# A change to a kernel

A Trainium2 kernel in raw Bass. Each change is traced through the code before it is run; then its result is given, and at the end why.

## The inputs

From the reference program:

~~~python
kernel_name = 'mk_flamingo_gated_d1_seqx_r2_279a30'
~~~

The reference program's inputs, by name, type and shape:

~~~text
x: float32 [8, 512, 512]
ctx_1024: float32 [8, 512, 512]
mask_SxS2_bk1: bool [512, 512]
g_xattn: float32 [1]
g_ffn: float32 [1]
L0_xattn_q_w: float32 [512, 512]
L0_xattn_q_b: float32 [512]
L0_xattn_k_w: float32 [512, 512]
L0_xattn_k_b: float32 [512]
L0_xattn_v_w: float32 [512, 512]
L0_xattn_v_b: float32 [512]
L0_xattn_o_w: float32 [512, 512]
L0_xattn_o_b: float32 [512]
L0_ffn_W_r: float32 [512, 512]
L0_ffn_W_k: float32 [512, 512]
L0_ffn_W_v: float32 [512, 512]
L0_ffn_mu_r: float32 [512]
L0_ffn_mu_k: float32 [512]
~~~

## The kernel

This version passes the check below. Parts that the changes do not touch are left out, as marked.

~~~python
from contextlib import ExitStack
import concourse.bass as bass
from concourse import mybir
F32 = mybir.dt.float32
F32R = mybir.dt.float32r
BF16 = mybir.dt.bfloat16
U8 = mybir.dt.uint8
I32 = mybir.dt.int32
ALU = mybir.AluOpType
ACT = mybir.ActivationFunctionType
P = 128
B, S, D = 8, 512, 512
NH, HD = 16, 32
CH = D // P
TT = S // P
GH = P // HD
GROUPS = NH // GH
# ... lines 18 to 25 left out
def parts(kind, n, *steps):
    return {step: [(kind, n, part, len(steps))] for part, step in enumerate(steps)}
# ... lines 28 to 33 left out
def out_side(pe_side, lag):
    table = [{} for _ in range(GROUPS)]
    for c in range(GROUPS):
        for step, items in pe_side[c].items():
            for kind, n, part, of in items:
                if part == of - 1:
# ... lines 40 to 66 left out
HEAD = 1
DMA_HEAD = 16
BANDS = 3
UNIT = 256
UM = UNIT // P
# ... lines 72 to 79 left out
def build(nc, x, ctxT, mask, g_xattn, g_ffn, wq, bq, wk, bk, wv, bv, wo, bo, wr, wkk, wvv, mur, muk, ident_d, xT_d, out,
# ... lines 81 to 84 left out
    def sem(name):
        return keep.enter_context(nc.semaphore(name))
    def sb(stack, name, shape, dt=F32):
        return stack.enter_context(nc.sbuf_tensor(name, shape, dt))
    with keep:
        banks = [keep.enter_context(nc.psum_tensor(f"bank{i}", [P, 512], F32)) for i in range(8)]
        ident = sb(keep, "ident", [P, P])
        gates = sb(keep, "gates", [P, 2])
        tg = sb(keep, "tg", [P, 2])
# ... lines 94 to 98 left out
        bv_row = sb(keep, "bv_row", [P, D])
        tgbo = sb(keep, "tgbo", [P, D])
# ... lines 101 to 105 left out
        w1_hi = [sb(stage1, f"w{n}_hi", [P, CH, D], F32R) for n in "qkv"]
        w1_lo = [sb(stage1, f"w{n}_lo", [P, CH, D], F32R) for n in "qkv"]
        act_hi = [sb(stage1, f"{n}T_hi", [P, CH, S], F32R) for n in ("x", "c")]
        act_lo = [sb(stage1, f"{n}T_lo", [P, CH, S], F32R) for n in ("x", "c")]
        x_rows = sb(stage1, "x_rows", [P, TT, D])
        cT_raw = sb(stage1, "cT_raw", [P, CH, S])
        qk_hi = [sb(stage1, f"{n}_hi", [P, S], F32R) for n in "qk"]
        qk_lo = [sb(stage1, f"{n}_lo", [P, S], F32R) for n in "qk"]
        stack = [[sb(stage1, f"{n}_stack{s}", [3 * HD, GH, S], F32R) for n in "qk"] for s in range(2)]
        v_sb = sb(stage1, "v_sb", [P, TT, D])
        pT = sb(stage1, "pT", [P, GH, TT, S])
        neg_s = sb(stage1, "neg_s", [P, SM_RING, S])
        probs = sb(stage1, "probs", [P, P_RING, S])
        mask_big = sb(stage1, "mask_big", [P, TT, S], BF16)
# ... lines 120 to 122 left out
        rden_bc = sb(stage1, "rden_bc", [P, S])
        ctx_sb = sb(stage1, "ctx_sb", [P, 2, S])
# ... lines 125 to 131 left out
        mask_u8 = probs[:].rearrange("p r k -> p (r k)").bitcast(U8)[:, 0:TT * S].rearrange("p (t k) -> p t k", t=TT)
# ... lines 133 to 135 left out
        def pair(name):
            return [sb(stage2, f"{name}_{part}", [P, CH, UNIT], F32R) for part in ("hi", "lo")]
        w2o_hi, w2k_hi, w2v_hi = [sb(stage2, f"w2{n}_hi", [P, CH, D], F32R) for n in "okv"]
        w2o_lo, w2k_lo, w2v_lo = [sb(stage2, f"w2{n}_lo", [P, CH, D], F32R) for n in "okv"]
        c_raw = halves("c_raw", CH, UNIT)
        w2r_hi = sb(stage2, "w2r_hi", [P, CH, D], F32R)
        c_hi, c_lo = pair("c")
        with ExitStack() as landing:
            w2r_raw = sb(landing, "w2r_raw", [P, CH, D])
        w2r_lo = sb(stage2, "w2r_lo", [P, CH, D], F32R)
        w2_hi, w2_lo = (w2o_hi, w2k_hi, w2r_hi, w2v_hi), (w2o_lo, w2k_lo, w2r_lo, w2v_lo)
        w2_raw = halves("w2_raw", CH, D)
        x_in = halves("x_in", UM, D)
        x1 = [w2_raw[1][:, h * UM:(h + 1) * UM, :] for h in range(2)]
        xh = sb(stage2, "xh", [P, UM, D])
        xT_first = sb(stage2, "xT_first", [P, CH, 1 + UNIT])
        diff = sb(stage2, "diff", [P, CH, UNIT])
        mix_k = sb(stage2, "mix_k", [P, CH, UNIT])
        mix_k_hi, mix_k_lo = pair("mix_k")
        mix_r = sb(stage2, "mix_r", [P, CH, UNIT])
        mix_r_hi, mix_r_lo = pair("mix_r")
        mix, mix_hi, mix_lo = (mix_k, mix_r), (mix_k_hi, mix_r_hi), (mix_k_lo, mix_r_lo)
        xT = (xT_first, sb(stage2, "xT_second", [P, CH, 1 + UNIT]))
        relu = sb(stage2, "relu", [P, UM, D])
        kact = sb(stage2, "kact", [P, UM, D])
        kact_hi = sb(stage2, "kact_hi", [P, CH, UNIT], F32R)
        kact_lo = sb(stage2, "kact_lo", [P, CH, UNIT], F32R)
        recept = sb(stage2, "recept", [P, UM, D])
        o_sb = sb(stage2, "o_sb", [P, 2, UM, D])
# ... lines 165 to 169 left out
        k_bank, r_bank, v_bank = banks[0:2], banks[2:4], (banks[4], banks[7])
# ... lines 171 to 184 left out
        part_st = [[sem(f"{n}_{part}_st") for part in ("hi", "lo")] for n in "qk"]
        stacked = [sem(f"{n}_stacked") for n in "qk"]
        copied = [[sem(f"{n}_copied_head{j}") for j in range(GH)] for n in "qk"]
        rows1_ld, rings_set, root_first = sem("rows1_ld"), sem("rings_set"), sem("root_first")
        second_mm, second_hi, second_lo = ([sem(f"{n}_second_{what}") for n in "qk"] for what in ("mm", "hi", "lo"))
        pv_mm = sem("pv_mm")
        s_mm, s_min, p_exp, p_tr = sem("s_mm"), sem("s_min"), sem("p_exp"), sem("p_tr")
        pt_out = [sem("pt_out_even"), sem("pt_out_odd")]
        rden_ready, rden_st, rden_ld, ctx_done = sem("rden_ready"), sem("rden_st"), sem("rden_ld"), sem("ctx_done")
        ctx_st = [sem("ctx_st0"), sem("ctx_st1")]
        w2_ld, w2r_ld = [sem("w2_ld0"), sem("w2_ld1")], sem("w2r_ld")
        o_last = [sem("o_last0"), sem("o_last1")]
        w2_hi_done, w2_lo_done = ([sem(f"w2_{what}_done{n}") for n in range(4)] for what in ("hi", "lo"))
        c2_ld, x2_ld = [sem("c2_ld0"), sem("c2_ld1")], [sem("x2_ld0"), sem("x2_ld1")]
        c2_hi, c2_lo, xb_done = sem("c2_hi"), sem("c2_lo"), sem("xb_done")
        o_mm, x1_done, bn2_done, mv2_done = sem("o_mm"), sem("x1_done"), sem("bn2_done"), sem("mv2_done")
        root_chain2, xh_done, t_mm, xT_done, carry_done = (
            sem("root_chain2"), sem("xh_done"), sem("t_mm"), sem("xT_done"), sem("carry_done"))
        diff_done, mix_done, mixhi_done, mixlo_done = sem("diff_done"), [sem("mixk"), sem("mixr")], [
            sem("mixk_hi"), sem("mixr_hi")], [sem("mixk_lo"), sem("mixr_lo")]
        k_mm, r_mm, v_mm = sem("k_mm"), sem("r_mm"), sem("v_mm")
        relu_done, kact_done, kacthi_done, kactlo_done, recept_done = (
            sem("relu_done"), sem("kact_done"), sem("kacthi_done"), sem("kactlo_done"), sem("recept_done"))
        y_done, o_done = sem("y_done"), sem("o_done")
        out_st = [sem("out_st0"), sem("out_st1")]
        def number(b, item, kinds):
            at = 0 if b is None else b + 1
            before = sum(len([i for i in order if i[0] in kinds]) for order in ORDERS[:at])
            return before + [i for i in ORDERS[at] if i[0] in kinds].index(item)
        def side_no(b, item):
            return number(b, item, "CTKQVR")
        def side_bank_of(b, item):
            if (b, item) == (None, ("V", 0)):
                return first_v_bank
            if item in T_ITEMS:
                return turn_bank[item[1]]
            if (b, item) == (B - 1, ("R", GROUPS - 1)):
                return r_bank[0]
            return side_bank[side_no(b, item) % SIDE_BANKS]
        o_bank = [side_bank_of(B - 1, item) for item in (("V", GROUPS - 1), ("R", GROUPS - 2))]
        def mm_no(b, item):
            return number(b, item, "TKQVR")
        def hi_no(b, item):
            return number(b, item, "CTKQ")
        def done(number):
            return number + 1 + SIDE_BANKS
        def listed(table, b, c, step):
# ... lines 232 to 237 stand in the diff
            return b * (GROUPS * TILES) + (c * TILES + i)
        def where(c, i):
            c, i = c + i // TILES, i % TILES
            return c % 2, i // TT, i % TT
        def blocks(bank):
            return bank[:].rearrange("p (a t) -> p a t", a=TT)
        CHAIN, CHAIN_FIRST = 3 + 4 * NEWTON, 3 + 3 * NEWTON
        block = keep.enter_context(nc.Block())
        @block.sync
        def _(sp):
            def load_x(t):
                sp.dma_start(x_rows[:, t, :], x[bass.ds(t * P, P), :]).then_inc(x_ld[t], 16)
            def load_ctx(b):
                if b == 1:
                    sp.wait_ge(bn_done, 2 * TT)
                if b > 1:
                    sp.wait_ge(ct_lo, (b - 1) * CH)
                sp.dma_start(cT_raw[:], ctxT[bass.ds(b * D, D), :].rearrange("(a p) t -> p a t", p=P)).then_inc(c_ld, 16)
            def load_w(n, w):
                sp.dma_start(pT[:, n, :, :], w.rearrange("(a p) e -> p a e", p=P)).then_inc(w_ld[n], 16)
            for t in range(TT):
                load_x(t)
            sp.dma_start(ident[:], ident_d).then_inc(ident_ld, 16)
            load_w(1, wk)
            load_ctx(0)
            for t, a in ((bq_col, bq), (bk_col, bk)):
                sp.dma_start(t[:], a).then_inc(bias_ld, 16)
            load_w(0, wq)
            load_w(2, wv)
            sp.dma_start(mask_u8, mask.rearrange("(t p) k -> p t k", p=P)).then_inc(mask_ld, 16)
            sp.dma_start(bv_row[:], bv.to_broadcast([P, D])).then_inc(bv_ld, 16)
            for t, a in ((mur_col, mur), (muk_col, muk)):
                sp.dma_start(t[:], a).then_inc(small_ld, 16)
            sp.dma_start(gates[:, 0:1], g_xattn.to_broadcast([P, 1])).then_inc(small_ld, 16)
            sp.dma_start(gates[:, 1:2], g_ffn.to_broadcast([P, 1])).then_inc(small_ld, 16)
            sp.dma_start(tgbo[:], bo.to_broadcast([P, D])).then_inc(small_ld, 16)
            def copy_rows(which, j, bands, source):
                for band in bands:
                    sp.dma_start(stack[0][which][HD * band:HD * (band + 1), j, :].bitcast(F32),
                                 source[which][HD * j:HD * (j + 1), :].bitcast(F32)).then_inc(copied[which][j], 16)
            sp.wait_ge(side_done, done(side_no(None, ("C", CH - 1))))
            sp.dma_start(cT_raw[:], x[bass.ds(S, S), :].rearrange("(p t) c -> p t c", t=TT)).then_inc(rows1_ld, 16)
            sp.wait_ge(side_done, done(side_no(None, ("K", 0))))
            for j in range(GH):
                copy_rows(1, j, (0, 2), qk_hi)
# ... lines 283 to 300 left out
            def load_bands(g, kind):
                which = "QK".index(kind)
                sp.wait_ge(s_mm, (g - 1) * TILES + HEAD)
                for part in range(2):
                    sp.wait_ge(part_st[which][part], g * 16)
                    for band in range(BANDS):
                        if ((0, 0, 1), (0, 1, 0))[which][band] == part:
                            sp.dma_start(stack[g % 2][which][HD * band:HD * (band + 1), :, :].bitcast(F32),
                                         qk_dram[g, which, part].rearrange("(j d) t -> d j t", j=GH)).then_inc(
                                             stacked[which], 16)
            def load_turned(b, h):
                sp.dma_start(c_raw[h][:], ctx_dram[bass.ds(b * D, D), :].rearrange("(a p) t -> p a t", p=P)[
                    :, :, h * UNIT:(h + 1) * UNIT]).then_inc(c2_ld[h], 16)
            def load_rows(b, h):
                sp.dma_start(x_in[h][:], x[bass.ds(b * S + h * UNIT, UNIT), :].rearrange(
# ... lines 316 to 324 left out
            def load_first_xT(a):
                sp.wait_ge(side_done, done(side_no(None, ("T", TT - 1))))
                sp.dma_start(x_rows[:, 2 + a, :], xT_d[bass.ds(D + a * P, P), :]).then_inc(xT_ld[a], 16)
            def spread_first_rows():
# ... lines 329 to 332 left out
                sp.dma_start(x_rows[:, 0:2, :].rearrange("p k t -> p (k t)"),
                             mr_dram[1:2, :].to_broadcast([P, 2 * S])).then_inc(mr_ld, 16)
            def store_context(b, c):
                sp.wait_ge(ctx_done, b * GROUPS + c + 1)
                sp.dma_start(ctx_dram[bass.ds(b * D + c * P, P), :], ctx_sb[:, c % 2, :]).then_inc(ctx_st[c % 2], 16)
# ... lines 338 to 341 left out
            def spread_rden(g):
                sp.wait_ge(rden_st, (g + 1) * 16)
                sp.wait_ge(ctx_done, g)
                for j in range(GH):
                    sp.dma_start(rden_bc[j * HD:(j + 1) * HD, :],
                                 rden_dram[g:g + 1, j * S:(j + 1) * S].to_broadcast([HD, S])).then_inc(rden_ld, 16)
            def batch(b):
                more = not is_last(b)
                for c in range(GROUPS):
# ... lines 351 to 356 left out
                    if c == 3 and more:
# ... lines 358 to 368 left out
                    elif more:
# ... lines 370 to 377 left out
                    if c == 1 and not more:
# ... lines 379 to 381 left out
                    if c == 2 and not more:
                        load_w2r()
                    if g:
                        store_context(*previous)
                    if c == 0 and more:
                        load_ctx(b + 1)
                    if c == 0 and b == 0:
                        for a in range(2):
                            load_first_xT(a)
                        spread_first_rows()
                    if c == 1:
                        store(b, "K", 3)
                    if c == 2 and more:
                        store(b, "Q", 4)
                    if c == 3 and more:
                        store(b, "K", 5)
                    if c == 0 and not more:
                        sp.wait_ge(x_lo, (B - 1) * CH)
                        sp.wait_ge(ct_lo, (B - 1) * CH)
                        load_w2(0)
                        load_w2(1)
                    if c == 1 and not more:
                        for which in range(2):
                            for part in range(2):
                                sp.wait_ge(part_st[which][part], (B * GROUPS - 1) * 16)
                        load_rows(0, 0)
                        load_rows(0, 1)
            for b in range(B):
                batch(b)
            sp.wait_ge(ctx_st[0], 16 * 2 * B + DMA_HEAD)
            sp.wait_ge(ctx_st[1], 16 * (2 * B - 1) + DMA_HEAD)
            store_rden(B - 1, GROUPS - 1)
            spread_rden(B * GROUPS - 1)
            def load_unit(u):
                b, h = u // 2, u % 2
                sp.wait_ge(c2_lo, u - 1)
                sp.wait_ge(x1_done, (u - 1) * UM)
                if is_last(b):
                    sp.wait_ge(ctx_st[1], 16 * 2 * B + DMA_HEAD)
                load_turned(b, h)
                load_rows(b, h)
            load_unit(2)
            def step2(b, h):
                u = b * 2 + h
                if u + 3 < 2 * B:
                    load_unit(u + 3)
                if b + h == 0:
# ... lines 429 to 436 stand in the diff
                             o_sb[:, h]).then_inc(out_st[h], 16)
            for b in range(B):
# ... lines 439 to 445 stand in the diff
                terms = [(w_hi, r_lo), (w_lo, r_hi), (w_hi, r_hi)]
                terms.append(terms.pop(last))
                for part, (left, right) in enumerate(terms):
                    if late and part == TERMS - 1:
                        late()
                    for a in range(CH):
                        mm = nc.tensor.matmul(dst, lhs(left, a), rhs(right, a), start=(part == 0 and a == 0),
                                              stop=(part == TERMS - 1 and a == CH - 1))
                return mm
            def share(total, part, of):
                return range(total * part // of, total * (part + 1) // of)
            def side(b, kind, n, part, of):
                item = (kind, n)
                bank = side_bank_of(b, item)
                if kind == "C":
                    return
                if part == 0 and kind != "T":
                    pe.wait_ge(side_done, side_no(b, item) + 1)
                if part == 0 and (b, kind, n) == (0, "V", 1):
                    pe.wait_ge(second_lo[0], 1)
                if (kind, n) == ("Q", 4):
                    pe.wait_ge(x_lo, b * CH + (share(CH * TERMS, part, of)[-1]) // TERMS + 1)
                if (kind, n) == ("K", 4):
                    pe.wait_ge(ct_lo, b * CH + (share(CH * TERMS, part, of)[-1]) // TERMS + 1)
                if kind == "T":
                    pe.wait_ge(xhat_done, n + 1)
                    for a in range(CH):
                        mm = nc.tensor.transpose(bank[:, a * P:(a + 1) * P], x_rows[:, n, a * P:(a + 1) * P], ident[:])
                if kind in "QK":
                    which = "QK".index(kind)
                    cols = slice((n % 4) * P, (n % 4 + 1) * P)
                    w_hi, w_lo, r_hi, r_lo = w1_hi[which], w1_lo[which], act_hi[which], act_lo[which]
                    for at in share(TERMS * CH, part, of):
                        left, right = ((w_hi, r_lo), (w_lo, r_hi), (w_hi, r_hi))[at % TERMS]
                        mm = nc.tensor.matmul(bank[:], left[:, at // TERMS, cols], right[:, at // TERMS, :],
                                              start=(at == 0), stop=(at == TERMS * CH - 1))
                if kind == "V":
                    for at in share(2 * TERMS * CH, part, of):
                        k, term, a = at // (TERMS * CH), at // CH % TERMS, at % CH
                        keys = 2 * (n % 2) + k
                        left, right = ((act_hi[1], w1_lo[2]), (act_lo[1], w1_hi[2]), (act_hi[1], w1_hi[2]))[term]
                        mm = nc.tensor.matmul(bank[:, k * UNIT:(k + 1) * UNIT], left[:, a, keys * P:(keys + 1) * P],
                                              right[:, a, n // 2 * UNIT:(n // 2 + 1) * UNIT],
                                              start=(term == 0 and a == 0), stop=(term == TERMS - 1 and a == CH - 1))
                if kind == "R":
                    if is_last(b) and n == GROUPS - 2:
                        pe.wait_ge(x1_done, 1)
                    pe.wait_ge(rden_ready, b * GROUPS + n + 1 + HEAD)
                    mm = nc.tensor.transpose(bank[0:TILES, 0:P], rden[:], ident[:])
                if part == of - 1:
# ... lines 496 to 508 left out
            def transpose_probs(b, c, i):
# ... lines 510 to 512 left out
                pe.wait_ge(pt_out[i % 2], b * (GROUPS * TILES // 2) + (c * TILES + i) // 2 + HEAD)
# ... lines 514 to 517 left out
            def context(b, c):
                for s in range(2):
                    pe.wait_ge(pt_out[s], (b * GROUPS + c + 1) * (TILES // 2) + HEAD)
# ... lines 521 to 535 left out
            def first_values(keys):
                for act_part, w in ((act_hi, w1_hi), (act_lo, w1_hi), (act_hi, w1_lo)):
                    if w is w1_lo:
                        pe.wait_ge(w_lo_done, 3)
                    for a in range(CH):
                        mm = nc.tensor.matmul(first_v_bank[:, keys * UNIT:(keys + 1) * UNIT],
                                              act_part[1][:, a, keys * P:(keys + 1) * P], w[2][:, a, 0:UNIT],
# ... lines 543 to 577 left out
            def batch(b):
                for c in range(GROUPS):
                    for i in range(TILES):
                        if i and not (is_last(b) and c == GROUPS - 1 and i + AHEAD_S >= TILES):
# ... lines 582 to 584 left out
                        if is_last(b):
# ... lines 586 to 589 left out
                    if is_last(b):
                        first_unit(c, TILES)
                    if not (is_last(b) and c == GROUPS - 1):
# ... lines 593 to 595 left out
            def first_unit(c, i):
                for kind, n, part, of in LAST_SIDE.get(c, {}).get(i, []):
                    if kind == "X":
                        first_turned(n)
                    if kind == "O":
                        first_o_proj(n // UM, n % UM, part, of)
            def first_turned(m):
# ... lines 603 to 607 left out
                for a in range(CH):
                    mm = nc.tensor.transpose(o_bank[m][:, a * P:(a + 1) * P], xh[:, m, a * P:(a + 1) * P], ident[:])
                mm.then_inc(t_mm, 1)
            def first_o_proj(h, m, part, of):
                bank = o_bank[1 - m if h == 0 else m]
                if part == 0:
# ... lines 614 to 621 left out
                for at in share(TERMS * CH, part, of):
                    if (h, m, at) == (1, 0, (TERMS - 1) * CH):
                        pe.wait_ge(c2_lo, 2)
                    left, right = ((c_hi, w2_lo[0]), (c_hi, w2_hi[0]), (c_lo, w2_hi[0]))[at // CH]
                    mm = nc.tensor.matmul(bank[:], left[:, at % CH, m * P:(m + 1) * P], right[:, at % CH, :],
                                          start=(at == 0), stop=(at == TERMS * CH - 1))
                if part == of - 1:
                    mm.then_inc(o_mm, 1)
            def transposes(b, h):
                u = b * 2 + h
                pe.wait_ge(kact_done, u * UM + HEAD)
                for m in range(UM):
                    pe.wait_ge(xh_done, u * UM + m + 1)
                    for a in range(CH):
                        mm = nc.tensor.transpose(k_bank[m][:, a * P:(a + 1) * P], xh[:, m, a * P:(a + 1) * P], ident[:])
                    mm.then_inc(t_mm, 1)
            for b in range(B):
                batch(b)
            def o_proj(b, h):
                u = b * 2 + h
                pe.wait_ge(c2_lo, u + 1)
                pe.wait_ge(x1_done, u * UM)
                for m in range(UM):
                    three_terms(o_bank[m][:], c_hi, c_lo, w2_hi[0], w2_lo[0],
                                lambda w, a: w[:, a, m * P:(m + 1) * P], lambda r, a: r[:, a, :]).then_inc(o_mm, 1)
            def k_proj(b, h):
                if b + h == 0:
                    pe.wait_ge(s_min, B * GROUPS * TILES + S_BANKS)
                pe.wait_ge(w2_lo_done[1], 1)
                pe.wait_ge(mixhi_done[0], b * 2 + h + 1)
                for m in range(UM):
                    for half in range(2):
                        n = 2 * m + half
                        mm = three_terms(k_bank[m][:, half * UNIT:(half + 1) * UNIT], w2_hi[1], w2_lo[1],
                                         mix_hi[0], mix_lo[0], lambda w, a: w[:, a, n * P:(n + 1) * P],
                                         lambda r, a: r[:, a, :], last=0,
                                         late=lambda: pe.wait_ge(mixlo_done[0], b * 2 + h + 1))
                    mm.then_inc(k_mm, 1)
            def r_proj(b, h):
                u = b * 2 + h
                pe.wait_ge(w2_lo_done[2], 1)
                pe.wait_ge(mixhi_done[1], u + 1)
                pe.wait_ge(recept_done, u * UM + HEAD)
                if u == 0:
                    pe.wait_ge(side_done, done(side_no(B - 1, ("R", GROUPS - 1))))
                for m in range(UM):
                    three_terms(r_bank[m][:], mix_hi[1], mix_lo[1], w2_hi[2], w2_lo[2],
                                lambda w, a: w[:, a, m * P:(m + 1) * P], lambda r, a: r[:, a, :], last=1,
                                late=lambda: pe.wait_ge(mixlo_done[1], u + 1)).then_inc(r_mm, 1)
            def v_proj(b, h):
                u = b * 2 + h
                pe.wait_ge(w2_lo_done[3], 1)
# ... lines 674 to 682 stand in the diff
                if h == 0:
                    transposes(b, 1)
                elif not is_last(b):
                    transposes(b + 1, 0)
                v_proj(b, h)
                if not is_last(b):
                    o_proj(b + 1, h)
            for b in range(B):
                step2(b, 0)
                step2(b, 1)
        @block.scalar
        def _(act):
            def split_w(n):
                act.wait_ge(w_ld[n], 16)
                nc.scalar.mul(w1_hi[n][:], pT[:, n], -SCALE if n == 0 else 1.0).then_inc(w_hi_done, 1)
            def side(b, kind, n):
                item = (kind, n)
                bank = side_bank_of(b, item)
                if kind in "VR":
                    return
                g = n if b is None else b * GROUPS + n
                if kind in "QK" and g > 1:
                    for stored in part_st["QK".index(kind)]:
                        act.wait_ge(stored, (g - 1) * 16)
                if kind == "C":
                    if n == 0:
                        act.wait_ge(c_ld, 16)
                    nc.scalar.copy(act_hi[1][:, n, :], cT_raw[:, n, :]).then_inc(side_hi, 1)
                    return
                act.wait_ge(side_mm, mm_no(b, item) + 1)
                if kind == "T":
                    nc.scalar.copy(act_hi[0][:, :, n * P:(n + 1) * P], blocks(bank)).then_inc(side_hi, 1)
                if kind in "QK":
                    which = "QK".index(kind)
                    bias = (bq_neg, bk_col)[which][:, n % 4:n % 4 + 1]
                    nc.scalar.activation(qk_hi[which][:], bank[:], ACT.Identity, bias=bias).then_inc(side_hi, 1)
            def second(kind):
                which = "QK".index(kind)
                act.wait_ge(second_mm[which], 1)
                for heads in copied[which]:
                    act.wait_ge(heads, BANDS * 16)
                nc.scalar.activation(qk_hi[which][:], second_bank[which][:], ACT.Identity,
                                     bias=(bq_neg, bk_col)[which][:, 1:2]).then_inc(second_hi[which], 1)
            def copy_queries(j):
                for band, source in enumerate((qk_hi, qk_hi, qk_lo)):
                    if j == 0 and band == 2:
# ... lines 729 to 731 left out
            def load_rows(b, t):
# ... lines 733 to 735 left out
                act.dma_start(x_rows[:, t % 2, :],
                              x[bass.ds(b * S, S), :].rearrange("(p t) c -> t p c", t=TT)[t]).then_inc(rows_ld[t % 2], 16)
            def load_xT(b, a):
                act.wait_ge(x_lo, (b - 1) * CH + (a - 1 if a >= 2 else 0))
                act.dma_start(x_rows[:, 2 + a % 2, :], xT_d[bass.ds(b * D + a * P, P), :]).then_inc(xT_ld[a % 2], 16)
# ... lines 741 to 744 left out
            def spread_mean_rstd(b):
                act.wait_ge(mr_st, b * 16)
                act.dma_start(x_rows[:, 0:2, :].rearrange("p k t -> p (k t)"),
                              mr_dram[b:b + 1, :].to_broadcast([P, 2 * S])).then_inc(mr_ld, 16)
# ... lines 749 to 760 left out
            def exp(b, c, i):
                if i == TILES and b * GROUPS + c:
                    act.wait_ge(rden_ready, b * GROUPS + c + HEAD)
# ... lines 764 to 788 left out
            nc.scalar.activation(tg[:], gates[:], ACT.Tanh).then_inc(consts, 1)
            for i in range(AHEAD_P):
                exp(0, 0, i)
            def tile_step(b, c, i):
                if not (is_last(b) and c == GROUPS - 1 and i + AHEAD_P >= TILES):
# ... lines 794 to 800 left out
            def batch(b):
                for c in range(GROUPS):
                    for i in range(TILES):
                        tile_step(b, c, i)
                        prepare(b, c, i)
                        if is_last(b) and (c, i) in LAST_TURNED:
# ... lines 807 to 809 left out
            def first_turned(m):
                act.wait_ge(t_mm, m + 1)
                nc.scalar.copy(xT[0][:, :, 1 + m * P:1 + (m + 1) * P], blocks(o_bank[m])).then_inc(xT_done, 1)
# ... lines 813 to 818 left out
            def xT_out(b, h):
                u = b * 2 + h
                if h == 1:
                    act.wait_ge(xT_done, u * UM)
                    nc.scalar.copy(xT[1][:, :, 0:1], xT[0][:, :, UNIT:UNIT + 1]).then_inc(carry_done, 1)
# ... lines 824 to 829 left out
            def step2(b, h):
                u = b * 2 + h
                for m in range(UM):
                    act.wait_ge(kact_done, u * UM + HEAD)
                    act.wait_ge(k_mm, u * UM + m + 1)
                    nc.scalar.activation(relu[:, m], k_bank[m][:], ACT.Relu).then_inc(relu_done, 1)
                act.wait_ge(kact_done, (u + 1) * UM + HEAD)
                nc.scalar.copy(kact_hi[:].rearrange("p a t -> p (a t)"),
                               kact[:].rearrange("p m d -> p (m d)")).then_inc(kacthi_done, 1)
                if not is_last(b):
                    context_hi(b + 1, h)
                act.wait_ge(y_done, u * UM + HEAD)
                for m in range(UM):
                    act.wait_ge(r_mm, u * UM + m + 1)
                    nc.scalar.activation(recept[:, m], r_bank[m][:], ACT.Sigmoid).then_inc(recept_done, 1)
                if not (h and is_last(b)):
# ... lines 846 to 856 left out
        def _(dve):
            def split_w(n):
                dve.wait_ge(w_hi_done, 1 + (1, 0, 2).index(n))
                nc.vector.scalar_tensor_tensor(out=w1_lo[n][:], in0=pT[:, n], scalar=-SCALE if n == 0 else 1.0,
                                               in1=w1_hi[n][:], op0=ALU.mult, op1=ALU.subtract).then_inc(w_lo_done, 1)
# ... lines 862 to 881 left out
            def side(b, kind, n):
                item = (kind, n)
                bank = side_bank_of(b, item)
                if kind == "V":
                    dve.wait_ge(side_mm, mm_no(b, item) + 1)
                    cols = slice(n // 2 * UNIT, (n // 2 + 1) * UNIT)
                    nc.vector.tensor_tensor(v_sb[:, 2 * (n % 2):2 * (n % 2) + 2, cols],
                                            bank[:].rearrange("p (k e) -> p k e", k=2),
                                            bv_row[:, None, cols].to_broadcast([P, 2, UNIT]), ALU.add).then_inc(side_done, 1)
                    return
                if kind == "R":
                    dve.wait_ge(side_mm, mm_no(b, item) + 1)
                    dve.wait_ge(ctx_st[n % 2], (b * 2 + n // 2) * 16 + DMA_HEAD)
# ... lines 895 to 900 left out
                if kind == "T":
                    t = slice(n * P, (n + 1) * P)
                    nc.vector.tensor_tensor(act_lo[0][:, :, t], blocks(bank), act_hi[0][:, :, t],
                                            ALU.subtract).then_inc(side_done, 1)
                if kind in "QK":
                    which = "QK".index(kind)
                    bias = (bq_neg, bk_col)[which][:, n % 4:n % 4 + 1]
                    nc.vector.scalar_tensor_tensor(out=qk_lo[which][:], in0=bank[:], scalar=bias, in1=qk_hi[which][:],
                                                   op0=ALU.add, op1=ALU.subtract).then_inc(side_done, 1)
            def divide(b, c):
# ... lines 911 to 913 left out
                nc.vector.tensor_tensor(ctx_sb[:, c % 2, :], pv_bank[:], rden_bc[:], ALU.mult).then_inc(ctx_done, 1)
            def mask_and_min(b, c, i):
                _, _, q = where(c, i)
                k = i % TILES
                dve.wait_ge(s_mm, tile_no(b, c, i) + 1 + HEAD)
                dve.wait_ge(p_exp, tile_no(b, c, i) + 1)
                nc.vector.tensor_tensor_reduce(neg_s[:, i % SM_RING, :], s_bank[tile_no(b, c, i) % S_BANKS][:], mask_big[:, q, :], 1.0,
                                               3e38, ALU.add, ALU.min, negmax[:, k:k + 1]).then_inc(s_min, 1)
# ... lines 922 to 929 left out
            def second(kind):
                which = "QK".index(kind)
                dve.wait_ge(second_hi[which], 1)
                nc.vector.scalar_tensor_tensor(out=qk_lo[which][:], in0=second_bank[which][:],
                                               scalar=(bq_neg, bk_col)[which][:, 1:2], in1=qk_hi[which][:],
                                               op0=ALU.add, op1=ALU.subtract).then_inc(second_lo[which], 1)
            def inverse_root_first():
# ... lines 937 to 942 left out
                link(nc.vector.tensor_scalar(ve, mv[:, :, 1], EPS, None, ALU.add))
                link(nc.vector.tensor_scalar(t.bitcast(I32), ve.bitcast(I32), -0.5, RSQRT_MAGIC, ALU.mult, ALU.add))
                link(nc.vector.tensor_copy(y, t))
                for _ in range(NEWTON):
                    link(nc.vector.scalar_tensor_tensor(out=t, in0=y, scalar=-0.5, in1=y, op0=ALU.mult, op1=ALU.mult))
                    link(nc.vector.tensor_tensor(t, t, ve, ALU.mult))
                    link(nc.vector.scalar_tensor_tensor(out=y, in0=t, scalar=1.5, in1=y, op0=ALU.add, op1=ALU.mult))
# ... lines 950 to 955 left out
            for t in range(TT):
                nc.vector.tensor_scalar(x_rows[:, t, :], x_rows[:, t, :], mv[:, t, 0:1], rstd[:, t:t + 1],
                                        ALU.subtract, ALU.mult).then_inc(xhat_done, 1)
# ... lines 959 to 966 left out
            nc.vector.tensor_scalar(mask_big[:], mask_u8, MASKED, None, ALU.mult).then_inc(mask_done, 1)
# ... lines 968 to 978 left out
            def gate_bias():
                dve.wait_ge(consts, 2)
                nc.vector.tensor_scalar(tgbo[:], tgbo[:], tg[:, 0:1], None, ALU.mult).then_inc(consts, 1)
            def tile_step(b, c, i):
                if not (is_last(b) and c == GROUPS - 1 and i + AHEAD_S >= TILES):
# ... lines 984 to 990 left out
            def batch(b):
                for c in range(GROUPS):
                    for i in range(TILES):
# ... lines 994 to 1005 left out
                        if is_last(b):
# ... lines 1007 to 1009 left out
                    if not (is_last(b) and c == GROUPS - 1):
                        side(b, "R", c)
                    if is_last(b):
# ... lines 1013 to 1016 left out
            def first_unit(c, i):
                if (c, i) in LAST_RESIDUAL:
# ... lines 1019 to 1023 left out
                    residual(0, 0, m, o_bank[1 - m])
# ... lines 1025 to 1034 left out
                if (c, i) == LAST_SECOND_RESIDUAL:
                    dve.wait_ge(xb_done, 2)
                    residual(0, 1, 0, o_bank[0])
            def residual(b, h, m, bank):
                dve.wait_ge(o_mm, (b * 2 + h) * UM + m + 1)
                nc.vector.scalar_tensor_tensor(out=x1[h][:, m], in0=bank[:], scalar=tg[:, 0:1],
                                               in1=x_in[h][:, m], op0=ALU.mult, op1=ALU.add).then_inc(x1_done, 1)
            def residual_stats(b, h):
# ... lines 1043 to 1045 left out
                for m in range(UM):
                    dve.wait_ge(x1_done, u * UM + m + 1)
                    nc.vector.bn_stats(stats2[:, m, :], x1[h][:, m]).then_inc(bn2_done, 1)
# ... lines 1049 to 1051 left out
            def residual1(b, h):
                u = b * 2 + h
                dve.wait_ge(xb_done, u + 1)
                dve.wait_ge(o_done, u - 1 + HEAD)
                for m in range(UM):
                    residual(b, h, m, o_bank[m])
                residual_stats(b, h)
            def normalise2(b, h):
# ... lines 1060 to 1062 left out
                for m in range(UM):
                    nc.vector.tensor_scalar(xh[:, m], x1[h][:, m], mv2[:, m, 0:1], rstd2[:, m:m + 1],
                                            ALU.subtract, ALU.mult).then_inc(xh_done, 1)
            def difference(b, h):
                u = b * 2 + h
                dve.wait_ge(xT_done, (u + 1) * UM)
                if h == 1:
                    dve.wait_ge(carry_done, b + 1)
                dve.wait_ge(mix_done[1], u * CH)
                nc.vector.tensor_tensor(diff[:], xT[h][:, :, 1:1 + UNIT], xT[h][:, :, 0:UNIT],
                                        ALU.subtract).then_inc(diff_done, 1)
                dve.wait_ge(diff_done, u + 1)
            def mixed(b, h, n):
                dve.wait_ge(mixlo_done[n], b * 2 + h)
                for a in range(CH):
                    nc.vector.scalar_tensor_tensor(out=mix[n][:, a], in0=diff[:, a],
                                                   scalar=(muk_col, mur_col)[n][:, a:a + 1],
                                                   in1=xT[h][:, a, 0:UNIT], op0=ALU.mult,
                                                   op1=ALU.add).then_inc(mix_done[n], 1)
            def mixed_lo(b, h, n):
                dve.wait_ge(mixhi_done[n], b * 2 + h + 1)
                nc.vector.tensor_tensor(mix_lo[n][:], mix[n][:], mix_hi[n][:], ALU.subtract).then_inc(mixlo_done[n], 1)
            def step2(b, h):
                u = b * 2 + h
                more = not (h and is_last(b))
                nb, nh = (b, 1) if h == 0 else (b + 1, 0)
                if more and u:
                    residual1(nb, nh)
                mixed_lo(b, h, 1)
                if u == 0:
                    divide(B - 1, GROUPS - 1)
                dve.wait_ge(kactlo_done, u + HEAD)
                for m in range(UM):
                    dve.wait_ge(relu_done, u * UM + m + 1)
                    nc.vector.scalar_tensor_tensor(out=kact[:, m], in0=k_bank[m][:], scalar=0.0, in1=relu[:, m],
                                                   op0=ALU.max, op1=ALU.mult).then_inc(kact_done, 1)
                dve.wait_ge(kacthi_done, u + 1)
                nc.vector.tensor_tensor(kact_lo[:].rearrange("p a t -> p (a t)"), kact[:].rearrange("p m d -> p (m d)"),
                                        kact_hi[:].rearrange("p a t -> p (a t)"), ALU.subtract).then_inc(kactlo_done, 1)
                if more:
                    normalise2(nb, nh)
                if not is_last(b):
                    context_lo(b + 1, h)
                if more:
                    difference(nb, nh)
                    mixed(nb, nh, 0)
                    mixed(nb, nh, 1)
# ... lines 1110 to 1122 stand in the diff
            side(B - 1, "R", GROUPS - 1)
            residual(0, 1, 1, o_bank[1])
            residual_stats(0, 1)
            dve.wait_ge(pv_mm, B * GROUPS)
            mixed(0, 0, 1)
            for b in range(B):
                step2(b, 0)
                step2(b, 1)
        @block.gpsimd
        def _(pool):
            for ring, length in ((side_done, SIDE_BANKS), (s_min, S_BANKS), (p_exp, SM_RING), (p_tr, P_RING)):
                pool.sem_inc(ring, length)
            for signal in (s_mm, *pt_out, rden_ready, kact_done, y_done, recept_done, kactlo_done, o_done):
                pool.sem_inc(signal, HEAD)
            for signal in (*ctx_st, *out_st):
                pool.sem_inc(signal, DMA_HEAD)
            pool.sem_inc(rings_set, 1)
            def inverse_root(base, sem_, var, ve, y, t):
                n = [0]
                def link(ins):
                    n[0] += 1
                    ins.then_inc(sem_, 1)
                    pool.wait_ge(sem_, base + n[0])
                link(nc.gpsimd.tensor_scalar(ve, var, EPS, None, ALU.add))
                link(nc.gpsimd.tensor_scalar(t.bitcast(I32), ve.bitcast(I32), -0.5, RSQRT_MAGIC, ALU.mult, ALU.add))
                link(nc.gpsimd.tensor_copy(y, t))
                for _ in range(NEWTON):
                    link(nc.gpsimd.tensor_tensor(t, y, y, ALU.mult))
                    link(nc.gpsimd.tensor_tensor(t, t, ve, ALU.mult))
                    link(nc.gpsimd.tensor_scalar(t, t, -0.5, 1.5, ALU.mult, ALU.add))
                    link(nc.gpsimd.tensor_tensor(y, y, t, ALU.mult))
            def rstd_of(b):
                pool.wait_ge(mv_done, (b + 1) * TT)
                pool.wait_ge(root_first, CHAIN_FIRST)
                pool.wait_ge(mr_st, (b - 1) * 16)
                nc.gpsimd.tensor_copy(mean_rstd[:, 0, :], mv[:, :, 0]).then_inc(mr_copy, 1)
                inverse_root((b - 1) * CHAIN, root_chain, mv[:, :, 1], var_eps[:], mean_rstd[:, 1, :], newton[:])
            def centre(b, a):
                pool.wait_ge(xT_ld[a % 2], ((b - 1) * 2 + a // 2 + 1) * 16)
                pool.wait_ge(mr_ld, b * 16)
                nc.gpsimd.tensor_tensor(x_rows[:, 2 + a % 2, :], x_rows[:, 2 + a % 2, :], x_rows[:, 0, :],
                                        ALU.subtract).then_inc(x_mid, 1)
            def scale_rows(b, a):
                pool.wait_ge(x_mid, (b - 1) * CH + a + 1)
                nc.gpsimd.tensor_tensor(x_rows[:, 2 + a % 2, :], x_rows[:, 2 + a % 2, :], x_rows[:, 1, :],
                                        ALU.mult).then_inc(x_hat, 1)
# ... lines 1169 to 1200 left out
            def add_bias(b, h):
                pool.wait_ge(x2_ld[h], b * 16 + 16)
                nc.gpsimd.tensor_tensor(x_in[h][:], x_in[h][:], tgbo[:, None, :].to_broadcast([P, UM, D]),
                                        ALU.add).then_inc(xb_done, 1)
# ... lines 1205 to 1208 left out
            def step2(b, h):
                u = b * 2 + h
                if h and is_last(b):
# ... lines 1212 to 1214 left out
                if not is_last(b):
# ... lines 1216 to 1218 left out
                pool.wait_ge(y_done, (u + 1) * UM + HEAD)
                nc.gpsimd.tensor_tensor(o_sb[:, h], o_sb[:, h], x1[h], ALU.add).then_inc(o_done, 1)
            def split_w2(n):
# ... lines 1222 to 1227 left out
                for a in range(CH):
                    nc.gpsimd.tensor_copy(w2_hi[n][:, a, :], raw[:, a, :]).then_inc(w2_hi_done[n], 1)
                for a in range(CH):
                    pool.wait_ge(w2_hi_done[n], a + 1)
                    ins = nc.gpsimd.tensor_tensor(w2_lo[n][:, a, :], raw[:, a, :], w2_hi[n][:, a, :], ALU.subtract)
# ... lines 1233 to 1241 left out
            def first_bias(h):
                pool.wait_ge(x2_ld[h], 16)
                for m in range(UM):
                    ins = nc.gpsimd.tensor_tensor(x_in[h][:, m], x_in[h][:, m], tgbo[:], ALU.add)
# ... lines 1246 to 1261 left out
def kernel(x, ctx_1024, mask_SxS2_bk1, g_xattn, g_ffn, L0_xattn_q_w, L0_xattn_q_b, L0_xattn_k_w, L0_xattn_k_b,
# ... lines 1263 to 1273 left out
    arrays = {
        "x": np.asarray(x).reshape(B * S, D),
        "ctxT": np.ascontiguousarray(np.asarray(ctx_1024).transpose(0, 2, 1)).reshape(B * D, S),
# ... lines 1277 to 1285 left out
        "xT_d": np.ascontiguousarray(np.asarray(x).transpose(0, 2, 1)).reshape(B * D, S),
# ... lines 1287 to 1290 left out
    out = nc.dram_tensor("out", (B * S, D), F32, kind="ExternalOutput").ap()
    ctx_dram = nc.dram_tensor("ctx_dram", (B * D, S), F32, kind="Internal").ap()
    qk_dram = nc.dram_tensor("qk_dram", (B * GROUPS, 2, 2, P, S), F32, kind="Internal").ap()
    mr_dram = nc.dram_tensor("mr_dram", (B, 2 * S), F32, kind="Internal").ap()
# ... lines 1295 to 1297 left out
    return result.results[0]["out"].reshape(B, S, D)
~~~

## The check

Each version is built for the chip and then run in the instruction-level simulator with its race detector on. The run must end, and the outputs must be finite and agree with the reference within bounds. A version can fail by a data race, a semaphore race, a deadlock, NaN or inf, wrong values, a read of memory that it has not written, or a refusal by the build. The simulator fills memory that was never written with NaN and refuses most reads of bytes that still belong to an earlier tile. The race detector takes semaphore waits and drains, with what follows from them, as order. Queue order serves between TensorE's matmuls and transposes, except in the row-tile case below; on another engine it does not order a compute instruction's write after an earlier compute instruction's read, whatever the distance. It also counts as data races, when nothing orders them, two engines on one PSUM bank and 32-partition quadrant, reads included; two matmuls from different row tiles of one tiling mode into one bank and quadrant; and two Pool instructions in which different Q7 cores both read or both write the same 16 partitions, the cores being counted from each operand's start partition. A wait on an engine's compute instruction covers its earlier compute instructions. Most reads of SBUF or PSUM bytes last written under another tensor's name are refused, padding included.

## Change 1, to the kernel above

~~~diff
--- before.py
+++ after.py
@@ -232,6 +232,10 @@
             return table[is_last(b)][c].get(step, [])
         def is_last(b):
             return b == B - 1
+        def column_parts(b, h, m):
+            if is_last(b) and h == 1 and m == UM - 1:
+                return slice(0, UNIT), slice(UNIT, D)
+            return (slice(0, D),)
         def by_dve(b, c, i):
             return i % 2 == 0 and not (is_last(b) and (c, i) in LAST_BY_ACT)
         def tile_no(b, c, i):
@@ -429,8 +433,10 @@
                     store_context(B - 1, GROUPS - 1)
                 if h and is_last(b):
                     for m in range(UM):
-                        sp.wait_ge(o_last[m], 1)
-                        sp.dma_start(out[bass.ds(b * S + h * UNIT + m * P, P), :], o_sb[:, h, m]).then_inc(out_st[h], 16)
+                        for part, cols in enumerate(column_parts(b, h, m)):
+                            sp.wait_ge(o_last[m], part + 1)
+                            sp.dma_start(out[bass.ds(b * S + h * UNIT + m * P, P), cols], o_sb[:, h, m, cols]).then_inc(
+                                out_st[h], 16)
                     return
                 sp.wait_ge(o_done, b * 2 + h + 1 + HEAD)
                 sp.dma_start(out[bass.ds(b * S + h * UNIT, UNIT), :].rearrange("(m p) c -> p m c", p=P),
@@ -439,7 +445,7 @@
                 step2(b, 0)
                 step2(b, 1)
             sp.wait_ge(out_st[0], 16 * B + DMA_HEAD)
-            sp.wait_ge(out_st[1], 16 * (B - 1 + UM) + DMA_HEAD)
+            sp.wait_ge(out_st[1], 16 * (B - 1 + UM + 1) + DMA_HEAD)
         @block.tensor
         def _(pe):
             def three_terms(dst, w_hi, w_lo, r_hi, r_lo, lhs, rhs, last=2, late=None):
@@ -674,9 +680,10 @@
                 pe.wait_ge(kacthi_done, u + 1)
                 pe.wait_ge(y_done, u * UM + HEAD)
                 for m in range(UM):
-                    three_terms(v_bank[m][:], kact_hi, kact_lo, w2_hi[3], w2_lo[3],
-                                lambda w, a: w[:, a, m * P:(m + 1) * P], lambda r, a: r[:, a, :], last=1,
-                                late=lambda: pe.wait_ge(kactlo_done, u + 1 + HEAD)).then_inc(v_mm, 1)
+                    for part, cols in enumerate(column_parts(b, h, m)):
+                        three_terms((v_bank[m], o_bank[0])[part][:, cols], kact_hi, kact_lo, w2_hi[3], w2_lo[3],
+                                    lambda w, a: w[:, a, m * P:(m + 1) * P], lambda r, a: r[:, a, cols], last=1,
+                                    late=lambda: pe.wait_ge(kactlo_done, u + 1 + HEAD)).then_inc(v_mm, 1)
             def step2(b, h):
                 k_proj(b, h)
                 r_proj(b, h)
@@ -1110,13 +1117,15 @@
                     mixed_lo(nb, nh, 0)
                 dve.wait_ge(out_st[h], b * 16 + DMA_HEAD)
                 for m in range(UM):
-                    dve.wait_ge(v_mm, u * UM + m + 1)
-                    dve.wait_ge(recept_done, u * UM + m + 1 + HEAD)
-                    nc.vector.scalar_tensor_tensor(out=o_sb[:, h, m], in0=v_bank[m][:], scalar=tg[:, 1:2],
-                                                   in1=recept[:, m], op0=ALU.mult, op1=ALU.mult).then_inc(y_done, 1)
-                    if not more:
-                        dve.wait_ge(y_done, u * UM + m + 1 + HEAD)
-                        nc.vector.tensor_tensor(o_sb[:, h, m], o_sb[:, h, m], x1[h][:, m], ALU.add).then_inc(o_last[m], 1)
+                    for part, cols in enumerate(column_parts(b, h, m)):
+                        dve.wait_ge(v_mm, u * UM + m + part + 1)
+                        dve.wait_ge(recept_done, u * UM + m + 1 + HEAD)
+                        nc.vector.scalar_tensor_tensor(out=o_sb[:, h, m, cols], in0=(v_bank[m], o_bank[0])[part][:, cols],
+                                                       scalar=tg[:, 1:2], in1=recept[:, m, cols], op0=ALU.mult, op1=ALU.mult).then_inc(y_done, 1)
+                        if not more:
+                            dve.wait_ge(y_done, u * UM + m + part + 1 + HEAD)
+                            nc.vector.tensor_tensor(o_sb[:, h, m, cols], o_sb[:, h, m, cols], x1[h][:, m, cols],
+                                                    ALU.add).then_inc(o_last[m], 1)
             for b in range(B):
                 batch(b)
             mixed_lo(0, 0, 0)
~~~

### Trace

1. Hunks in order.
 - `column_parts(b, h, m)` is a new helper. It gives two column slices, 0:256 and 256:512, for b=7, h=1, m=1, and one full slice otherwise.
 - SP: the last unit's stores loop over the parts. This touches `o_last[m]`, `out_st[1]`, `out` and `o_sb[:, 1, m, cols]`.
 - SP: the closing wait on `out_st[1]` grows by 16.
 - PE `v_proj`: the product is split by columns. Part 1 goes to `o_bank[0][:, 256:512]`, and `v_mm` gains one increment.
 - DVE: the gate product and the final add are split by columns. This touches `v_mm`, `y_done`, `o_last`, `recept` and `x1`.

2. Helper. With UM = 256/128 = 2, B = 8 and D = 512, the split applies only to unit u=15, m=1. For u=0 and u=8 every m yields `(slice(0, D),)`, so part is 0 and all formulas fall back to the old ones. `is_last` stands just above it. PE, DVE and SP all call it with (b, h, m) of the same unit, so the three sides agree on which tile is split.

3. PE operands. At u=15, m=0 the destination is `v_bank[0][:, 0:512]`. At m=1, part 0 it is `v_bank[1][:, 0:256]`, and part 1 is `o_bank[0][:, 256:512]`. The moving operand is `r[:, a, cols]` from `[P, CH, D]`, which is 128 by 256. The destination is 256 fp32 columns at byte 1024 of one bank. Width 256 into half of a bank is within the one-bank limit. The lambda holds `cols` by name, but `three_terms` calls it before the loop advances. Does the stationary side change? No: `w[:, a, m*P:(m+1)*P]` still picks the 128 tokens of m.

4. Accumulation flags. Each `three_terms` call sets `start` on its first matmul and sums 3 x 4 = 12 matmuls. The Trainium skill's PSUM page says a first matmul clears the written-bits over the whole bank on its quadrants. Could part 1's start disturb part 0's partial sum? Part 0's group has closed before part 1 begins, and part 1 is aimed at another bank if `o_bank[0]` differs from `v_bank[1]`. That is the next question.

5. Which bank is `o_bank[0]`? It is `side_bank_of(B - 1, ("V", GROUPS - 1))`, and the table behind it is left out. The passing code bounds it. In `step2(6, 1)` PE runs `v_proj(6, 1)` and then `o_proj(7, 1)`. The latter waits for `c2_lo` 16 and for `x1_done` 30. The 30th `x1_done` comes from `residual1(7, 0)`, at the head of DVE's `step2(6, 1)`, before DVE reads `v_bank` of unit 13. So `o_proj` may write `o_bank` while DVE reads `v_bank`. A shared bank would be a conflict in the passing version, hence they are distinct. The same reasoning separates it from `r_bank`: ACT's sigmoid of unit 13 is not among the waits before `o_proj(7, 1)`. Thus DVE reading banks[7] while PE writes part 1 does not collide.

6. Is `o_bank[0]` free when PE writes it at u=15? Its last filling is `o_proj(7, 1)` with m=0. Its last reader is `residual(7, 1, 0, o_bank[0])`, reached in DVE's `step2(7, 0)` through `residual1(nb, nh)` with (nb, nh) = (7, 1). That precedes the y products of u=14 in the same DVE stream. PE waits `pe.wait_ge(y_done, u * UM + HEAD)` = 31, that is, HEAD 1 plus all 30 products of units 0 to 14. The check lets a wait on an engine's instruction cover its earlier ones, so both residual reads are ordered before the write. The printed code issues no later `o_proj`, since `not is_last(b)` guards it.

7. `v_mm` count. Units 0 to 14 give 30. At u=15 there are three more: 31, 32, 33. DVE waits `u * UM + m + part + 1`: 31 for m=0, 32 for (1, 0), 33 for (1, 1). All increments are PE's, in order, because the Trainium skill states that matmuls complete in program order. For u=7, m=1 the wait is 16, as before.

8. `y_done` count. Before u=15 it stands at 31. The product for m=0 brings 32, and the wait is 30+0+0+1+1 = 32. For (1, 0) it is 33 against 33, and for (1, 1) it is 34 against 34. Each in-place add therefore follows the write it reads. Could the extra increment satisfy some other waiter early? ACT waits at most 30 + 1 = 31, and so does PE. Pool waits `(u + 1) * UM + HEAD`, which is 31 at u=14, before the new count exists. Pool's last-unit branch (lines 1212–1214) is left out.

9. DVE operands. `in0` reads 256 columns of one PSUM bank. `recept[:, m, cols]` is SBUF, and `tg[:, 1:2]` is a pointer scalar. Only one tensor comes from PSUM, as the Trainium skill requires. The columns match: part 1 reads 256:512 of `o_bank[0]`, exactly what PE wrote; part 0 reads 0:256 of `v_bank[1]`. No unwritten PSUM half is touched. `recept_done` still waits 30+m+1+1, covering the whole row tile written by ACT. `x1[h][:, m, cols]` was written by `residual` in full, and DVE waited on it in `residual_stats`.

10. Stores. `o_last[1]` now reaches 2; SP waits 1, then 2. `o_last[0]` reaches 1 and is waited for at 1. All increments come from DVE, whose queue the Trainium skill gives as strict FIFO. Is the part-0 DMA reading bytes that DVE writes next? It reads columns 0:256 of `o_sb[:, 1, 1]`, and DVE's part 1 writes 256:512, which is disjoint. Both DMAs have 128 x 256 on each side, and together they fill the row tile of `out`.

11. Reuse of `o_sb` and the total of `out_st[1]`. DVE's `dve.wait_ge(out_st[h], b * 16 + DMA_HEAD)` at b=7 is 128, that is, the head of 16 plus seven stores. The last three stores are issued only after `o_last`, which follows that wait, so they cannot help to meet it. At the end there are 7 + 3 = 10 stores: 160 + 16 = 176, and the closing wait is 16*(7+2+1)+16 = 176. Waiting for the full sum is sound with several DMAs in flight, since only all their increments reach it.

12. Write after read on `v_bank[1]` at u=15: DVE's read for unit 14 is covered by `y_done` 31. The repeated `late` wait on `kactlo_done` is already met on its later calls and cannot block. No SBUF is added.

13. Weighing. No fault emerged. The riskiest new access is PE's write to `o_bank[0]` in unit 15; `pe.wait_ge(y_done, u * UM + HEAD)` closes it, because DVE's residual read precedes the counted products. The remaining doubt lies in the left-out bank table and in Pool's last branch. The forecast is a pass.

Verdict before the run: it passes the check (chance of passing: 93 in 100).

### Result

The version passed the check.

## Why change 1 passed

A near version failed with a data race:

~~~text
PsumBankConflict: PSUM bank conflict (core 0): DVE READ(bank7) and the earlier PE WRITE(bank7) both use PSUM bank 7, partitions 0-31, and nothing orders them: the earlier instruction is PE instruction #6716 and engine DVE is only synchronized with PE instructions through #6704.
Prior Instruction I-10195 :  PE Matmult out=[dt.float32@bank7_set+256:[[512, 128], [1, 256]]] in=[dt.float32r@w2v_hi_set+1792:[[2048, 128], [1, 256]], dt.float32r@kact_lo_set+896:[[1024, 128], [1, 128]]] start_tensor_calc=False stop_tensor_calc=True tile_size=(128, 128) tile_position=(0, 0)  update:S[v_mm]++1
[cut]
~~~

From that version to this one:

~~~diff
--- before.py
+++ after.py
@@ -681,6 +681,6 @@
                 pe.wait_ge(y_done, u * UM + HEAD)
                 for m in range(UM):
-                    for cols in column_parts(b, h, m):
-                        three_terms(v_bank[m][:, cols], kact_hi, kact_lo, w2_hi[3], w2_lo[3],
+                    for part, cols in enumerate(column_parts(b, h, m)):
+                        three_terms((v_bank[m], o_bank[0])[part][:, cols], kact_hi, kact_lo, w2_hi[3], w2_lo[3],
                                     lambda w, a: w[:, a, m * P:(m + 1) * P], lambda r, a: r[:, a, cols], last=1,
                                     late=lambda: pe.wait_ge(kactlo_done, u + 1 + HEAD)).then_inc(v_mm, 1)
@@ -1121,6 +1121,6 @@
                         dve.wait_ge(v_mm, u * UM + m + part + 1)
                         dve.wait_ge(recept_done, u * UM + m + 1 + HEAD)
-                        nc.vector.scalar_tensor_tensor(out=o_sb[:, h, m, cols], in0=v_bank[m][:, cols], scalar=tg[:, 1:2],
-                                                       in1=recept[:, m, cols], op0=ALU.mult, op1=ALU.mult).then_inc(y_done, 1)
+                        nc.vector.scalar_tensor_tensor(out=o_sb[:, h, m, cols], in0=(v_bank[m], o_bank[0])[part][:, cols],
+                                                       scalar=tg[:, 1:2], in1=recept[:, m, cols], op0=ALU.mult, op1=ALU.mult).then_inc(y_done, 1)
                         if not more:
                             dve.wait_ge(y_done, u * UM + m + part + 1 + HEAD)
~~~

The risky moment is unit 15, m=1. DVE multiplies columns 0:256 out of `v_bank[1]` after `v_mm` 32, while PE may already be writing columns 256:512. What keeps this right is `(v_bank[m], o_bank[0])[part][:, cols]`, used on both PE and DVE, which puts the second half in another bank.

The near version used `v_bank[m][:, cols]` for both halves. Its message names a DVE read and PE #6716 writing at bank7+256. DVE was ordered only through #6704, and 6716 - 6704 = 12, the matmuls of one `three_terms` call. The prior operands, `kact_lo_set+896` and `w2v_hi_set+1792`, fit a=3, m=1 and the second half. The DVE instruction is cut off; likely it is the part-0 product.

The deciding rule is in the PSUM skill page and the check: two engines may not use one bank and quadrant unordered, even at disjoint columns. By that page the near version risks `PSUM_COLLISION` on the chip (not run).

Moving the half is safe because `pe.wait_ge(y_done, u * UM + HEAD)` is 31. That count follows every unit-14 product, and those follow `residual(7, 1, ...)`, the last printed reader of `o_bank[0]`.

The trace in hindsight. The forecast was right. Step 5 decided it: `o_bank[0]` must differ from `banks[7]`, so DVE's part-0 read and PE's part-1 write do not share a bank. Step 6 closed the reuse through `y_done` 31. Recounted: `v_mm` 31, 32, 33; `y_done` waits 32, 33, 34; ten stores on `out_st[1]`, 160 + 16 = 176. The bank table is left out, and step 5 inferred distinctness from orders that the passing kernel leaves open; the near message confirms bank 7 for `v_bank[1]` but prints no number for `o_bank[0]`. Step 8's doubt over Pool's hidden last branch is settled for the simulator by the pass.

To carry over. When a PSUM result is split by columns so that one engine drains the first part while TensorE fills the next, check that the parts lie in different banks, and that the borrowed bank's last reader is ordered before the new write.
